# A change to a kernel

A Trainium2 kernel in Tile for eight cores. Each change is traced through the code before it is run; then its result is given, and at the end why.

## The inputs

From the reference program:

~~~python
kernel_name = 'mk_early_fusion_d1_tok_img1024_r4_7d7561'
~~~

The reference program's inputs, by name, type and shape, before any split over the cores:

~~~text
x: bfloat16 [32, 3, 224, 224]
txt: bfloat16 [32, 128, 256]
L0_tok_W_embed: bfloat16 [768, 256]
L0_tok_b_embed: bfloat16 [256]
L0_tok_pos_embed: bfloat16 [1, 196, 256]
L0_attn_Wq: bfloat16 [8, 32, 32]
L0_attn_Wk: bfloat16 [8, 32, 32]
L0_attn_Wv: bfloat16 [8, 32, 32]
L0_attn_W1: bfloat16 [256, 256]
L0_attn_W2: bfloat16 [256, 256]
L0_attn_gn_w: bfloat16 [256]
L0_attn_gn_b: bfloat16 [256]
L0_ffn_gate_w: bfloat16 [8, 256]
L0_ffn_w1: bfloat16 [8, 256, 1024]
L0_ffn_w2: bfloat16 [8, 1024, 256]
~~~

## The kernel

This version passes the check below.

~~~python
import ml_dtypes
import numpy as np
from concourse import bass, mybir
BF = mybir.dt.bfloat16
F32 = mybir.dt.float32
I32 = mybir.dt.int32
ALU = mybir.AluOpType
ACTF = mybir.ActivationFunctionType
AX = mybir.AxisListType
T = 108
NTOK = 324
K_SLOTS = 81
D = 256
E = 8
LN_EPS = 1e-5
GROUPS = [[0], [1], [2], [3]]
WIN = 6
ORDER = None
SLOTS = 11
C_ID, C_BD, C_QG, C_KG, C_IOTA, C_MASK, C_SEL = 0, 128, 256, 904, 1552, 1876, 2524
C_END = 2740
I_TOK, I_HI, I_OR, I_LO, I_END = 0, 3, 51, 99, 180
def input_shard_spec():
    eight = ("core_a", "core_b", "hbm")
    return {"x": (eight, None, None, None), "txt": (eight, None, None)}
def _constants():
    heads = 8
    lin = np.linspace(np.log(1.0 / 512.0), np.log(1.0 / 32.0), heads)
    gam = (1.0 - np.exp(lin)).astype(np.float32).astype(np.float64)
    c = np.zeros((128, C_END), np.float64)
    c[:, C_ID : C_ID + 128] = np.eye(128)
    q = np.arange(128)
    c[:, C_BD : C_BD + 128] = (q[:, None] // 32) == (q[None, :] // 32)
    tok = np.arange(NTOK)
    for hf in range(2):
        h = hf * 4 + q // 32
        c[:, C_QG + hf * NTOK : C_QG + (hf + 1) * NTOK] = gam[h][:, None] ** tok[None, :]
        c[:, C_KG + hf * NTOK : C_KG + (hf + 1) * NTOK] = gam[h][:, None] ** -tok[None, :].astype(np.float64)
    c[:, C_IOTA : C_IOTA + NTOK] = tok[None, :] - 162
    slot = np.arange(E * K_SLOTS)
    c[:, C_MASK : C_MASK + E * K_SLOTS] = (q[:, None] % E) == (slot[None, :] // K_SLOTS)
    for i in range(2):
        c[8 * i : 8 * i + 8, C_SEL + i * T : C_SEL + (i + 1) * T] = 1.0
    return c.astype(np.float32).astype(ml_dtypes.bfloat16)
def _int_constants():
    c = np.zeros((T, I_END), np.int32)
    tok = np.arange(T)[:, None] + T * np.arange(3)[None, :]
    c[:, I_TOK : I_TOK + 3] = (tok - 162).astype(np.float32).view(np.int32)
    c[:, I_HI : I_HI + 48] = ~0x1FF
    c[:, I_OR : I_OR + 48] = np.repeat(511 - tok, 16, axis=1)
    c[:, I_LO : I_LO + K_SLOTS] = 0x1FF
    return c
def bcast(ap, dim, n):
    a = ap.unsqueeze(dim)
    shape = list(a.shape)
    shape[dim] = n
    return a.broadcast_to(shape)
def backwards(ap):
    (ps, pn), (s, n) = ap.ap
    return bass.AP(ap.tensor, ap.offset + s * (n - 1), [[ps, pn], [-s, n]])
def kernel(tc, ins, outs):
    nc = tc.nc
    out = outs[0]
    x, txt = ins["x"], ins["txt"]
    const_dram = nc.inline_tensor(_constants(), name="consts")
    iconst_dram = nc.inline_tensor(_int_constants(), name="iconsts")
    ident32_dram = nc.inline_tensor(np.eye(128, dtype=np.float32), name="ident32")
    V, A, P, G = nc.vector, nc.scalar, nc.tensor, nc.gpsimd
    from contextlib import ExitStack
    with ExitStack() as st:
        cp = st.enter_context(tc.sbuf_pool(name="cp", bufs=1))
        wk = st.enter_context(tc.sbuf_pool(name="wk", bufs=2))
        gp = st.enter_context(tc.sbuf_pool(name="gp", bufs=2))
        xp = st.enter_context(tc.sbuf_pool(name="xp", bufs=4))
        sp = st.enter_context(tc.sbuf_pool(name="sp", bufs=SLOTS))
        sm = st.enter_context(tc.sbuf_pool(name="sm", bufs=3))
        pp = st.enter_context(tc.psum_pool(name="pp", bufs=8))
        def bank(dt=F32):
            return pp.tile([128, 512 if dt == F32 else 1024], dt, tag="bank", name="bank")
        con = cp.tile([128, C_QG], BF, name="con")
        gam = cp.tile([128, C_IOTA - C_QG], BF, name="gam")
        iota_t = cp.tile([T, NTOK], BF, name="iota_t")
        rout = cp.tile([16, C_END - C_MASK], BF, name="rout")
        wemb = cp.tile([96, 8, D], BF, name="wemb")
        xs = [None] * 4
        hs = [None] * 4
        def slot():
            return sp.tile([128, 4096], BF, name="slot", tag="slot")
        def load_x(b):
            t = xp.tile([128, 3264], BF, name="xt", tag="xt")[0:96]
            for gi in range(2):
                for c in range(3):
                    w = 224 - 8 * gi
                    dst = t[48 * gi + 16 * c : 48 * gi + 16 * c + 16, 0:3136].rearrange("p (y w) -> p y w", y=14)
                    src = x[b, c, :, 8 * gi :].rearrange("(y p) w -> p y w", p=16)
                    nc.sync.dma_start(out=dst[:, :, 0:w], in_=src)
            xs[b] = t
        def load_txt(b):
            h = cp.tile([T, 3, D], BF, name=f"h{b}")
            nc.sync.dma_start(out=h[88:108, 1], in_=txt[b, 0:20, :])
            nc.sync.dma_start(out=h[:, 2], in_=txt[b, 20:128, :])
            hs[b] = h
        we = ins["L0_tok_W_embed"].rearrange("(cp g i) e -> g cp i e", g=2, i=8)
        for gi in range(2):
            nc.scalar.dma_start(out=wemb[48 * gi : 48 * gi + 48], in_=we[gi])
        nc.scalar.dma_start(out=con[:], in_=const_dram[:, 0:C_QG])
        load_x(0)
        pos = cp.tile([T, 2, D], BF, name="pos")
        pe = ins["L0_tok_pos_embed"]
        nc.scalar.dma_start(out=pos[:, 0], in_=pe[0, 0:T, :])
        nc.scalar.dma_start(out=pos[0:88, 1], in_=pe[0, T:196, :])
        nc.scalar.dma_start(out=gam[:], in_=const_dram[:, C_QG:C_IOTA])
        bemb = cp.tile([T, D], BF, name="bemb")
        G.dma_start(out=bemb[:], in_=ins["L0_tok_b_embed"][:].unsqueeze(0).broadcast_to([T, D]))
        V.tensor_add(pos[:, 0], pos[:, 0], bemb[:])
        V.tensor_add(pos[0:88, 1], pos[0:88, 1], bemb[0:88])
        def load_w(name, src, shape, q):
            t = cp.tile(shape, BF, name=name)
            q.dma_start(out=t[:], in_=src)
            return t
        qkv = []
        for nm in ("Wq", "Wk", "Wv"):
            qkv.append(
                load_w(nm, ins["L0_attn_" + nm].rearrange("(f h) d e -> (h d) f e", f=2), [128, 2, 32], G)
            )
        wq, wkk, wv = qkv
        w1g = load_w("w1g", ins["L0_attn_W1"].rearrange("(f p) e -> p f e", p=128), [128, 2, D], G)
        w2f = load_w("w2f", ins["L0_attn_W2"].rearrange("(f p) e -> p f e", p=128), [128, 2, D], G)
        gate8 = load_w("gate8", ins["L0_ffn_gate_w"][:, :], [E, D], G)
        gn16 = cp.tile([128, 2, 2], BF, name="gn16")
        G.dma_start(out=gn16[:, 0], in_=ins["L0_attn_gn_w"].rearrange("(f p) -> p f", p=128))
        G.dma_start(out=gn16[:, 1], in_=ins["L0_attn_gn_b"].rearrange("(f p) -> p f", p=128))
        ident32 = cp.tile([128, 128], F32, name="ident32")
        G.dma_start(out=ident32[:], in_=ident32_dram[:, :])
        icon = cp.tile([T, I_END], I32, name="icon")
        G.dma_start(out=icon[:], in_=iconst_dram[:, :])
        G.dma_start(out=iota_t[:], in_=const_dram[0:T, C_IOTA : C_IOTA + NTOK])
        G.dma_start(out=rout[:], in_=const_dram[0:16, C_MASK:C_END])
        mhalf = cp.tile([T, 8], F32, name="mhalf")
        G.memset(mhalf[:], -0.5)
        topws = []
        for i in range(len(GROUPS)):
            t = cp.tile([48, 162], F32, name=f"topw{i}")
            G.memset(t[:], 0.0)
            topws.append(t)
        gn = cp.tile([128, 2, 2], F32, name="gn")
        G.tensor_scalar(gn[:], gn16[:], 2.0, None, op0=ALU.mult)
        w2g = cp.tile([128, 2, D], BF, name="w2g")
        V.tensor_scalar(w2g[:], w2f[:], 0.5, None, op0=ALU.mult)
        load_txt(0)
        load_x(1)
        load_txt(1)
        for b in (2, 3):
            load_x(b)
            load_txt(b)
        wslots = [slot() for _ in range(E)]
        w1s = [None] * E
        w2s = [None] * E
        for e in range(E):
            w1s[e] = wslots[e][:, 0:2048].rearrange("p (f n) -> p f n", f=2)
            w2s[e] = wslots[e][:, 2048:4096].rearrange("p (f n) -> p f n", f=8)
        def load_expert(e):
            for w, src in ((w1s[e], ins["L0_ffn_w1"][e]), (w2s[e], ins["L0_ffn_w2"][e])):
                ld = nc.sync.dma_start(out=w, in_=src.rearrange("(f p) n -> p f n", p=128))
                if e >= SLOTS - 8:
                    tc.add_manual_dep(
                        ld.ins,
                        marks[3].ins.name,
                        mybir.DependencyInfo(mybir.DependencyClass.NoSync, mybir.DependencyReason.DATA),
                        reason="the batches take their slots first",
                    )
        ident = con[:, C_ID : C_ID + 128]
        bd = con[:, C_BD : C_BD + 128]
        iota = iota_t[:]
        qgam = gam[:, 0 : 2 * NTOK].rearrange("p (f n) -> p f n", f=2)
        kgam = gam[:, 2 * NTOK : 4 * NTOK].rearrange("p (f n) -> p f n", f=2)
        wT = cp.tile([32, 2, 2, 128], BF, name="wT")
        ps = bank(BF)
        for i, w in enumerate((wq, wkk)):
            for f in range(2):
                P.transpose(ps[0:32, (i * 2 + f) * 128 : (i * 2 + f + 1) * 128], w[:, f, :], ident)
        V.tensor_copy(wT[:].rearrange("p a b c -> p (a b c)"), ps[0:32, 0:512])
        abd = cp.tile([128, 2, 128], BF, name="abd")
        ps = bank()
        for f in range(2):
            P.matmul(ps[:, f * 128 : (f + 1) * 128], lhsT=wT[:, 0, f], rhs=wT[:, 1, f], start=True, stop=True)
        V.tensor_mul(abd[:], ps[:, 0:256].rearrange("p (f n) -> p f n", f=2), bcast(bd, 1, 2))
        vsum = cp.tile([128, 2], F32, name="vsum")
        V.tensor_reduce(vsum[:], wv[:], axis=AX.X, op=ALU.add)
        V.tensor_scalar_mul(vsum[:], vsum[:], 1.0 / 32.0)
        wvc = cp.tile([128, 2, 32], BF, name="wvc")
        V.tensor_sub(wvc[:], wv[:], bcast(vsum[:], 2, 32))
        wvbd = cp.tile([128, 2, 128], BF, name="wvbd")
        for f in range(2):
            V.tensor_mul(
                wvbd[:, f].rearrange("p (h e) -> p h e", h=4),
                bd.rearrange("p (h e) -> p h e", h=4),
                bcast(wvc[:, f], 1, 4),
            )
        gwT = cp.tile([128, 2, E], BF, name="gwT")
        ps = bank(BF)
        for f in range(2):
            P.transpose(ps[:, f * 8 : f * 8 + 8], gate8[:, f * 128 : (f + 1) * 128], ident[0:E, 0:E])
        V.tensor_copy(gwT[:].rearrange("p f e -> p (f e)"), ps[:, 0:16])
        def wide(full):
            return T if full else 128
        def transposed(src, t):
            t = t.rearrange("p (f n) -> p f n", f=2)
            ps = bank(BF)
            for f in range(2):
                for c in range(3):
                    P.transpose(
                        ps[:, f * NTOK + c * T : f * NTOK + (c + 1) * T],
                        src[:, c, f * 128 : (f + 1) * 128],
                        ident[0:T, 0:T],
                    )
            A.copy(t, ps[:, 0 : 2 * NTOK].rearrange("p (f n) -> p f n", f=2))
            return t
        def layernorm(src, dst):
            stt = sm.tile([T, 3, 6], F32, name="bnst", tag="bnst")
            mv = sm.tile([T, 3, 2], F32, name="mv", tag="mv")
            rstd = sm.tile([T, 3], F32, name="rstd", tag="rstd")
            for c in (2, 0, 1):
                V.bn_stats(stt[:, c], src[:, c])
            for c in (2, 0, 1):
                V.bn_aggr(mv[:, c], stt[:, c])
            G.tensor_scalar(rstd[:], mv[:, :, 1], LN_EPS, None, op0=ALU.add)
            G.tensor_tensor(rstd[:], rstd[:], mhalf[:, 0:3], op=ALU.pow)
            yield 2.8
            for c in range(3):
                V.tensor_scalar(
                    dst[:, c], src[:, c], mv[:, c, 0:1], rstd[:, c : c + 1], op0=ALU.subtract, op1=ALU.mult
                )
            yield 1.0
        att = {}
        marks = {}
        marks_name = [None]
        def attention(b):
            xt, h = xs[b], hs[b]
            ps = bank()
            for c in range(2):
                for i in range(8):
                    o = 16 * T * c + i
                    n = 128 if c == 0 else 88
                    P.matmul(
                        ps[0:n, c * D : (c + 1) * D],
                        lhsT=xt[:, o : o + 16 * (n - 1) + 1 : 16],
                        rhs=wemb[:, i],
                        start=i == 0,
                        stop=False,
                    )
                k = T if c == 0 else 88
                P.matmul(ps[0:n, c * D : (c + 1) * D], lhsT=ident[0:k, 0:n], rhs=pos[0:k, c], start=False, stop=True)
            A.copy(h[:, 0], ps[0:T, 0:D])
            A.copy(h[0:88, 1], ps[0:88, D : 2 * D])
            yield 3.0
            s1, s2 = slot(), slot()
            pT = s1[0:T, 0 : 24 * T]
            xk = s1[:, 2592:3240].rearrange("p (f n) -> p f n", f=2)
            qT = s1[:, 3240:3888].rearrange("p (f n) -> p f n", f=2)
            xn = s2[0:T, 0:768].rearrange("p (c d) -> p c d", c=3)
            v = s2[0:T, 768:1536].rearrange("p (c d) -> p c d", c=3)
            rc = s2[0:T, 1536:2304]
            sl = s2[:, 2304:2952].rearrange("p (f n) -> p f n", f=2)
            yield from layernorm(h, xn)
            xT = transposed(xn, s2[:, 2952:3600])
            xTf = s2[:, 2952:3600]
            yield 1.5
            xq = wk.tile([128, 2, NTOK], BF, name="xq", tag="xq")
            V.tensor_mul(xq[:], xT[:, :, 0:NTOK], qgam)
            marks_name[0] = xk.name
            G.tensor_tensor(xk[:, :, 0:NTOK], xT[:, :, 0:NTOK], kgam, op=ALU.mult)
            for f in range(2):
                ps = bank()
                P.matmul(ps[:, 0:NTOK], lhsT=abd[:, f], rhs=xq[:, f], start=True, stop=True)
                A.copy(qT[:, f, 0:NTOK], ps[:, 0:NTOK])
            yield 0.8
            for cs in ((0, 1), (2,)):
                ps = bank()
                for c in cs:
                    for f in range(2):
                        n = wide(f and c == 2)
                        P.matmul(
                            ps[0:n, (c % 2) * D + f * 128 : (c % 2) * D + (f + 1) * 128],
                            lhsT=xk.rearrange("p f n -> p (f n)")[:, f * NTOK + c * T : f * NTOK + c * T + n],
                            rhs=wvbd[:, f],
                            start=True,
                            stop=True,
                        )
                n = len(cs)
                if n == 2:
                    A.copy(v[:, 0:2].rearrange("p c d -> p (c d)"), ps[0:T, :])
                else:
                    V.tensor_copy(v[:, 2], ps[0:T, 0:D])
            yield 0.6
            def blk(r, c, f):
                return (r * 6 + c * 2 + f) * T
            for cs in ((0, 1), (2,)):
                pss = [bank() for _ in range(4)]
                for ci, c in enumerate(cs):
                    for f in range(2):
                        for r in range(4):
                            o, n = f * NTOK + c * T, wide(f and c == 2)
                            P.matmul(
                                pss[r][0:n, (ci * 2 + f) * T : (ci * 2 + f + 1) * T],
                                lhsT=xTf[32 * r : 32 * r + 32, o : o + n],
                                rhs=qT[32 * r : 32 * r + 32, f, c * T : (c + 1) * T],
                                start=True,
                                stop=True,
                                tile_position=(32 * r, 0),
                            )
                nblk = 2 * len(cs)
                for r in range(4):
                    dst = pT[:, blk(r, cs[0], 0) : blk(r, cs[0], 0) + nblk * T]
                    A.copy(dst, pss[r][0:T, 0 : nblk * T])
                    d3 = dst.rearrange("p (k n) -> p k n", k=nblk)
                    G.affine_select(
                        d3, d3, [[0, nblk], [1, T]], ALU.is_ge, 0.0, base=0, channel_multiplier=-1
                    )
                yield 0.8
            th = wk.tile([128, 2, NTOK], BF, name="th", tag="th")
            for f in range(2):
                ps = bank()
                for kf in range(2):
                    P.matmul(
                        ps[:, 0:NTOK],
                        lhsT=w1g[:, kf, f * 128 : (f + 1) * 128],
                        rhs=xT[:, kf, 0:NTOK],
                        start=kf == 0,
                        stop=kf == 1,
                    )
                A.activation(th[:, f], ps[:, 0:NTOK], ACTF.Tanh, scale=0.5)
                V.scalar_tensor_tensor(sl[:, f], th[:, f], 1.0, ps[:, 0:NTOK], op0=ALU.add, op1=ALU.mult)
            sbd = wk.tile([128, 2, 2, 128], BF, name="sbd", tag="sbd")
            pst = bank()
            for f in range(2):
                for s in range(2):
                    for c in range(s + 1):
                        P.matmul(
                            pst[:, (f * 2 + s) * 128 : (f * 2 + s + 1) * 128],
                            lhsT=xn[:, c, f * 128 : (f + 1) * 128],
                            rhs=v[:, c, f * 128 : (f + 1) * 128],
                            start=c == 0,
                            stop=c == s,
                        )
            V.tensor_mul(
                sbd[:].rearrange("p a b n -> p (a b) n"), pst[:].rearrange("p (k n) -> p k n", k=4), bcast(bd, 1, 4)
            )
            yield 2.5
            sq = wk.tile([T, 3 * D], BF, name="sq", tag="sq")
            for cs in ((0, 1), (2,)):
                ret = bank()
                for c in cs:
                    for f in range(2):
                        o = (c % 2) * D + f * 128
                        if c:
                            n, q0 = wide(f and c == 2), 3240 + f * NTOK + c * T
                            P.matmul(
                                ret[0:n, o : o + 128],
                                lhsT=s1[:, q0 : q0 + n],
                                rhs=sbd[:, f, c - 1],
                                start=True,
                                stop=False,
                                skip_group_check=True,
                            )
                        for r in range(4):
                            p0 = blk(r, c, f)
                            n = wide(f and c == 2)
                            P.matmul(
                                ret[0:n, o + 32 * r : o + 32 * r + 32],
                                lhsT=pT[:, p0 : p0 + n],
                                rhs=v[:, c, f * 128 + 32 * r : f * 128 + 32 * r + 32],
                                start=c == 0,
                                stop=True,
                                skip_group_check=True,
                            )
                n = len(cs) * D
                A.activation(sq[:, cs[0] * D : cs[0] * D + n], ret[0:T, 0:n], ACTF.Square)
                A.copy(rc[:, cs[0] * D : cs[0] * D + n], ret[0:T, 0:n])
            yield 2.2
            ss = sm.tile([T, 24], F32, name="ss", tag="ss")
            V.tensor_reduce(ss[:], sq[:].rearrange("p (k n) -> p k n", n=32), axis=AX.X, op=ALU.add)
            yield 0.9
            V.tensor_scalar(ss[:], ss[:], 1.0 / 32.0, LN_EPS, op0=ALU.mult, op1=ALU.add)
            yield 0.25
            rs = sm.tile([T, 24], F32, name="rs", tag="rs")
            tmp = sm.tile([T, 24], F32, name="rtmp", tag="rtmp")
            V.tensor_scalar(rs[:].bitcast(I32), ss[:].bitcast(I32), -0.5, 1597463007.0, op0=ALU.mult, op1=ALU.add)
            yield 0.25
            for _ in range(2):
                V.tensor_mul(tmp[:], rs[:], rs[:])
                yield 0.25
                V.scalar_tensor_tensor(tmp[:], tmp[:], -0.5, ss[:], op0=ALU.mult, op1=ALU.mult)
                yield 0.25
                V.scalar_tensor_tensor(rs[:], tmp[:], 1.5, rs[:], op0=ALU.add, op1=ALU.mult)
                yield 0.25
            rn = wk.tile([T, 3, D], BF, name="rn", tag="rn")
            V.tensor_mul(
                rn[:].rearrange("p c (h n) -> p (c h) n", n=32),
                rc.rearrange("p (k n) -> p k n", n=32),
                bcast(rs[:], 2, 32),
            )
            yield 1.0
            oT = wk.tile([128, 2 * NTOK], BF, name="oT", tag="oT")
            prt = bank(BF)
            rT = wk.tile([128, 2, NTOK], BF, name="rT", tag="rT")
            for f in range(2):
                for c in range(3):
                    P.transpose(
                        prt[:, f * NTOK + c * T : f * NTOK + (c + 1) * T],
                        rn[:, c, f * 128 : (f + 1) * 128],
                        ident[0:T, 0:T],
                    )
                A.activation(
                    rT[:, f], prt[:, f * NTOK : (f + 1) * NTOK], ACTF.Identity,
                    bias=gn[:, 1, f : f + 1], scale=gn[:, 0, f : f + 1],
                )
                V.tensor_tensor(oT[:, f * NTOK : (f + 1) * NTOK], sl[:, f], rT[:, f], op=ALU.add)
            yield 2.0
            for cs in ((0, 1), (2,)):
                ph = bank()
                for c in cs:
                    o = (c % 2) * D
                    n = wide(c == 2)
                    P.matmul(ph[0:n, o : o + D], lhsT=ident[0:T, 0:n], rhs=h[:, c], start=True, stop=False)
                    for f in range(2):
                        q0 = f * NTOK + c * T
                        P.matmul(
                            ph[0:n, o : o + D], lhsT=oT[:, q0 : q0 + n], rhs=w2g[:, f],
                            start=False, stop=f == 1,
                        )
                n = len(cs)
                if n == 2:
                    A.copy(h[:, 0:2].rearrange("p c d -> p (c d)"), ph[0:T, :])
                else:
                    V.tensor_copy(h[:, 2], ph[0:T, 0:D])
            yield 2.0
            xn2 = gp.tile([T, 3, D], BF, name="xn2", tag="xn2", bufs=4)
            yield from layernorm(h, xn2)
            xT2 = transposed(xn2, wk.tile([128, 2 * NTOK], BF, name="xT2", tag="xT2")[:])
            yield 1.5
            pz = bank()
            for c in range(3):
                for f in range(2):
                    P.matmul(
                        pz[0:T, c * E : (c + 1) * E],
                        lhsT=xT2[:, f, c * T : (c + 1) * T],
                        rhs=gwT[:, f],
                        start=f == 0,
                        stop=f == 1,
                    )
            z = pz[0:T, 0:24].rearrange("p (c e) -> p c e", e=E)
            mx = sm.tile([T, 3], F32, name="mx", tag="mx")
            V.tensor_reduce(mx[:], z, axis=AX.X, op=ALU.max)
            zz = sm.tile([T, 3, E], F32, name="zz", tag="zz", bufs=4)
            V.tensor_sub(zz[:], z, bcast(mx[:], 2, E))
            zf = zz[:].rearrange("p c e -> p (c e)")
            A.activation(zf, zf, ACTF.Exp)
            yield 1.5
            V.tensor_reduce(mx[:], zz[:], axis=AX.X, op=ALU.add)
            yield 0.25
            V.reciprocal(mx[:], mx[:])
            yield 0.25
            V.tensor_mul(zz[:], zz[:], bcast(mx[:], 2, E))
            yield 0.25
            V.tensor_scalar(zf, zf, 1e-30, None, op0=ALU.max)
            yield 0.25
            att[b] = (xn2, zz)
        dis = {}
        def route(gi):
            g = GROUPS[gi]
            n = len(g) * E
            key = sm.tile([T, 3, n], F32, name="key", tag="key", bufs=2)
            for i, b in enumerate(g):
                V.tensor_tensor(
                    key[:, :, i * E : (i + 1) * E].bitcast(I32),
                    att[b][1][:].bitcast(I32),
                    icon[:, I_HI : I_HI + 24].rearrange("p (c e) -> p c e", e=E),
                    op=ALU.bitwise_and,
                )
            yield 0.25
            V.tensor_tensor(
                key[:].bitcast(I32),
                key[:].bitcast(I32),
                icon[:, I_OR : I_OR + 48].rearrange("p (c e) -> p c e", c=3)[:, :, 0:n],
                op=ALU.bitwise_or,
            )
            yield 0.3
            ps = bank()
            for c in range(3):
                P.transpose(ps[0:n, c * T : (c + 1) * T], key[:, c], ident32[0:T, 0:T])
            w = topws[gi]
            A.copy(w[0:n], ps[0:n, 0:162])
            V.tensor_copy(w[32 : 32 + n], ps[0:n, 162:NTOK])
            yield 1.5
            m = gp.tile([48, 88], F32, name="m", tag="m")
            for r in range(11):
                m8 = m[:, 8 * r : 8 * r + 8]
                V.max(m8, w[:])
                yield 0.4
                if r < 10:
                    V.match_replace(w[:], m8, w[:], -1.0)
                    yield 0.4
            rb = gp.tile([16, K_SLOTS], F32, name="rb", tag="rb")
            V.tensor_copy(rb[0:n], backwards(m[32 : 32 + n, 0:K_SLOTS]))
            yield 0.3
            V.tensor_tensor(rb[0:n], rb[0:n], m[0:n, 0:K_SLOTS], op=ALU.max)
            yield 0.3
            lo = gp.tile([16, 2, K_SLOTS], I32, name="lo", tag="lo")
            V.tensor_tensor(lo[0:n, 0], rb[0:n].bitcast(I32), icon[0:n, I_LO : I_LO + K_SLOTS], op=ALU.bitwise_and)
            V.tensor_tensor(
                lo[0:n, 1],
                rb[0:n].bitcast(I32),
                bcast(icon[0:n, I_HI : I_HI + 1], 1, K_SLOTS).squeeze(2),
                op=ALU.bitwise_and,
            )
            yield 0.3
            gib = gp.tile([16, 2, K_SLOTS], BF, name="gib", tag="gib")
            V.tensor_scalar(gib[0:n, 0], lo[0:n, 0], -1.0, 349.0, op0=ALU.mult, op1=ALU.add)
            V.tensor_copy(gib[0:n, 1], lo[0:n, 1].bitcast(F32))
            yield 0.3
            zt = gp.tile([16, 2, E * K_SLOTS], BF, name="zt", tag="zt", bufs=1)
            for k in range(2):
                V.tensor_tensor(
                    zt[0:n, k].rearrange("p (e j) -> p e j", e=E),
                    bcast(gib[0:n, k], 1, E),
                    rout[0:n, 0 : E * K_SLOTS].rearrange("p (e j) -> p e j", e=E),
                    op=ALU.mult,
                )
            yield 0.6
            for i, b in enumerate(g):
                xn2 = att[b][0]
                sel = rout[0:n, C_SEL - C_MASK + i * T : C_SEL - C_MASK + (i + 1) * T]
                ib = gp.tile([T, E * K_SLOTS], BF, name="ib", tag="ib", bufs=1)
                for a in range(2):
                    ps = bank()
                    P.matmul(ps[0:T, 0:324], lhsT=sel, rhs=zt[0:n, 0, a * 324 : (a + 1) * 324], start=True, stop=True)
                    A.copy(ib[:, a * 324 : (a + 1) * 324], ps[0:T, 0:324])
                ps = bank()
                for k in range(2):
                    for w6 in range(WIN):
                        o = k * WIN + w6
                        P.matmul(
                            ps[0:T, o : o + 1], lhsT=zt[0:n, k, w6 * T : (w6 + 1) * T], rhs=sel[:, 0:1],
                            start=True, stop=True,
                        )
                col = gp.tile([T, 2 * WIN], F32, name="col", tag="col")
                V.tensor_copy(col[:], ps[0:T, 0 : 2 * WIN])
                yield 1.3
                s = gp.tile([T, 3, E * K_SLOTS], BF, name="onehot", tag="onehot", bufs=1)
                for c in range(3):
                    V.tensor_scalar(
                        s[:, c], ib[:], icon[:, I_TOK + c : I_TOK + c + 1].bitcast(F32), None, op0=ALU.is_equal
                    )
                yield 1.0
                hold = xp.tile([128, 3264], BF, name="xt", tag="xt")
                gt = hold[0:T, 0 : WIN * NTOK]
                xin = hold[:, 1964:3260].rearrange("p (f e j) -> p f e j", f=2, e=E)
                for a in range(2):
                    for f in range(2):
                        ps = bank()
                        for c in range(3):
                            P.matmul(
                                ps[:, 0:324],
                                lhsT=xn2[:, c, f * 128 : (f + 1) * 128],
                                rhs=s[:, c, a * 324 : (a + 1) * 324],
                                start=c == 0,
                                stop=c == 2,
                            )
                        A.copy(xin[:, f, a * 4 : a * 4 + 4].rearrange("p e j -> p (e j)"), ps[:, 0:324])
                        yield 0.4
                dis[b] = (gt, xin)
                for w6 in range(WIN):
                    V.tensor_scalar(
                        gt[:, w6 * NTOK : (w6 + 1) * NTOK], iota, col[:, w6 : w6 + 1], col[:, WIN + w6 : WIN + w6 + 1],
                        op0=ALU.is_equal, op1=ALU.mult,
                    )
                    yield 0.1
        def ffn(b):
            gt, xin = dis[b]
            h2 = hs[b]
            y = gp.tile([T, WIN, D], BF, name="y", tag="y", bufs=1)
            yT = gp.tile([128, 2, E * K_SLOTS], BF, name="yT", tag="yT")
            def up(e, hT, q):
                ps = bank()
                for k in range(4):
                    fo = q * 4 + k
                    for f in range(2):
                        P.matmul(
                            ps[:, k * K_SLOTS : (k + 1) * K_SLOTS],
                            lhsT=w1s[e][:, f, fo * 128 : (fo + 1) * 128],
                            rhs=xin[:, f, e],
                            start=f == 0,
                            stop=f == 1,
                        )
                A.activation(hT[:, q * 4 * K_SLOTS : (q + 1) * 4 * K_SLOTS], ps[:, 0 : 4 * K_SLOTS], ACTF.Gelu)
            def down(e, hT):
                ps = bank()
                for f in range(2):
                    for fo in range(8):
                        P.matmul(
                            ps[:, f * K_SLOTS : (f + 1) * K_SLOTS],
                            lhsT=w2s[e][:, fo, f * 128 : (f + 1) * 128],
                            rhs=hT[:, fo * K_SLOTS : (fo + 1) * K_SLOTS],
                            start=fo == 0,
                            stop=fo == 7,
                        )
                A.copy(
                    yT[:, :, e * K_SLOTS : (e + 1) * K_SLOTS],
                    ps[:, 0 : 2 * K_SLOTS].rearrange("p (f j) -> p f j", f=2),
                )
            def flip(w6):
                ps = bank(BF)
                for f in range(2):
                    P.transpose(ps[0:T, f * 128 : (f + 1) * 128], yT[:, f, w6 * T : (w6 + 1) * T], ident)
                V.tensor_copy(y[:, w6], ps[0:T, 0:D])
            flips = {2: 0, 3: 1, 4: 2, 6: 3, 7: 4, 8: 5}
            prev = None
            for e in range(E + 2):
                hT = None
                if e < E:
                    hT = wk.tile([128, E * K_SLOTS], BF, name="hT", tag="hT", bufs=3)
                    up(e, hT, 0)
                    yield 0.35
                    up(e, hT, 1)
                    yield 0.35
                if prev is not None:
                    down(e - 1, prev)
                    yield 0.66
                if e - 1 in flips:
                    flip(flips[e - 1])
                    yield 0.13
                prev = hT
            outt = gp.tile([T, 3, D], BF, name="outt", tag="outt")
            ov = out[:, :, :].rearrange("(r b) (c p) d -> p r b c d", r=8, c=3)
            for c in range(3):
                po = bank()
                for w6 in range(WIN):
                    o = w6 * NTOK + c * T
                    n = wide(c == 2)
                    P.matmul(po[0:n, 0:D], lhsT=gt[:, o : o + n], rhs=y[:, w6], start=w6 == 0, stop=w6 == WIN - 1)
                V.tensor_tensor(outt[:, c], po[0:T, 0:D], h2[:, c], op=ALU.add)
                yield 0.8
                step("S", lambda c=c: send(b, c, outt), (outt,))
        def send(b, c, outt):
            ov = out[:, :, :].rearrange("(r b) (c p) d -> p r b c d", r=8, c=3)
            recv = gp.tile([T, 8, D], BF, name="recv", tag="recv")
            with tc.collective(replica_groups=[list(range(8))], shared_outs=[recv[:]], sems=1) as cc:
                (rs,) = cc.sems
                inc = cc.remote_dma_broadcast_einops(recv[:], outt[:, c], remote_sem=rs, repeat="R p f -> S p R f")
                cc.wait_inc(rs, inc, acquire=[recv[:]])
            nc.sync.dma_start(out=ov[:, :, b, c], in_=recv[:])
        steps = []
        stream = [None]
        def step(engine, fn, args):
            steps.append((stream[0], engine, fn, args))
        class Recorder:
            def __init__(self, engine, letter):
                self.engine, self.letter = engine, letter
            def __getattr__(self, name):
                method = getattr(self.engine, name)
                def record(*args, **kw):
                    step(self.letter, lambda: method(*args, **kw), args + tuple(kw.values()))
                return record
        V, A, P, G = (Recorder(e, l) for e, l in ((nc.vector, "V"), (nc.scalar, "A"), (nc.tensor, "P"), (nc.gpsimd, "G")))
        def record(name, gen):
            stream[0] = name
            for _ in gen:
                pass
        for b in range(4):
            record(f"A{b}", attention(b))
        for gi in range(len(GROUPS)):
            record(f"R{gi}", route(gi))
        for b in range(4):
            record(f"F{b}", ffn(b))
        units = []
        bank_of = None
        for s, l, fn, args in steps:
            key = (s, args[0].name) if l == "P" else None
            if key is None or key != bank_of:
                units.append((s, l, []))
            bank_of = key
            units[-1][2].append((fn, args))
        Eng = mybir.EngineType
        loads = list(range(E))
        manual = {Eng.PE, Eng.Activation, Eng.DVE, Eng.Pool}
        with tc.manual_schedule(engines=manual) if ORDER else ExitStack():
            for u in ORDER or range(len(units)):
                s, l, ops = units[u]
                while loads and (loads[0] < SLOTS - 8 or marks.get(3)):
                    load_expert(loads.pop(0))
                for fn, args in ops:
                    i = fn()
                    if s == "A3" and l == "G" and args[0].name == marks_name[0]:
                        marks[3] = i
~~~

## The check

Each version is built for the chip and then run in the instruction-level simulator with its race detector on. The run must end, and the outputs must be finite and agree with the reference within bounds. A version can fail by a data race, a semaphore race, a deadlock, NaN or inf, wrong values, a read of memory that it has not written, or a refusal by the build. The simulator fills memory that was never written with NaN and refuses most reads of bytes that still belong to an earlier tile. Tile gives a tile its slot at its first write; tiles of one tag take their slots in the order in which the code first writes them, while other ready work may be reordered; a deadlock over slots is found when the kernel is built. The race detector takes semaphore waits and drains, with what follows from them, as order. Queue order serves between TensorE's matmuls and transposes, except in the row-tile case below; on another engine it does not order a compute instruction's write after an earlier compute instruction's read, whatever the distance. It also counts as data races, when nothing orders them, two engines on one PSUM bank and 32-partition quadrant, reads included; two matmuls from different row tiles of one tiling mode into one bank and quadrant; and two Pool instructions in which different Q7 cores both read or both write the same 16 partitions, the cores being counted from each operand's start partition. A wait on an engine's compute instruction covers its earlier compute instructions. Most reads of SBUF or PSUM bytes last written under another tensor's name are refused, padding included.

## Change 1, to the kernel above

~~~diff
--- before.py
+++ after.py
@@ -15,7 +15,49 @@
 LN_EPS = 1e-5
 GROUPS = [[0], [1], [2], [3]]
 WIN = 6
-ORDER = None
+ORDER = [
+    3, 102, 201, 0, 14, 1, 2, 4, 15, 5, 99, 6, 7, 8, 9, 300, 10, 11, 12, 113, 17, 100,
+    13, 16, 101, 114, 103, 198, 104, 105, 106, 107, 108, 109, 18, 110, 20, 199, 22, 111, 19, 116, 112, 24,
+    212, 21, 115, 297, 23, 25, 202, 200, 213, 203, 204, 205, 206, 207, 208, 26, 117, 298, 119, 27, 121, 301,
+    118, 209, 123, 28, 120, 210, 311, 122, 124, 215, 211, 29, 35, 214, 31, 33, 30, 44, 36, 47, 32, 38,
+    40, 50, 34, 42, 216, 45, 218, 37, 220, 48, 46, 39, 217, 41, 49, 219, 125, 43, 221, 51, 299, 222,
+    312, 52, 302, 223, 126, 55, 303, 68, 304, 53, 305, 127, 128, 306, 54, 134, 307, 56, 130, 58, 129, 57,
+    143, 69, 131, 146, 308, 132, 59, 71, 309, 314, 135, 60, 74, 310, 72, 61, 313, 137, 62, 76, 139, 63,
+    75, 133, 89, 64, 65, 91, 141, 136, 149, 66, 90, 138, 67, 315, 317, 140, 144, 142, 319, 147, 70, 316,
+    73, 77, 318, 321, 145, 320, 224, 78, 225, 79, 227, 80, 226, 81, 229, 82, 83, 148, 233, 228, 231, 150,
+    84, 234, 242, 230, 236, 322, 238, 245, 85, 240, 151, 243, 246, 154, 244, 232, 152, 167, 248, 86, 235, 87,
+    153, 237, 88, 239, 92, 155, 247, 323, 241, 324, 93, 249, 156, 332, 325, 94, 168, 157, 326, 170, 328, 95,
+    173, 158, 327, 96, 159, 171, 97, 160, 329, 98, 161, 330, 396, 175, 162, 397, 174, 163, 188, 331, 164, 398,
+    165, 333, 190, 166, 189, 250, 334, 399, 253, 335, 169, 251, 400, 266, 336, 172, 337, 341, 401, 252, 176, 344,
+    338, 402, 254, 347, 177, 339, 255, 403, 340, 178, 267, 404, 342, 179, 269, 345, 272, 405, 180, 270, 181, 406,
+    182, 274, 256, 183, 273, 287, 184, 289, 407, 288, 257, 343, 408, 185, 409, 186, 410, 187, 411, 191, 412, 192,
+    413, 193, 258, 346, 414, 194, 415, 195, 348, 416, 349, 196, 417, 197, 352, 259, 418, 350, 365, 453, 419, 454,
+    260, 351, 420, 455, 261, 421, 353, 456, 262, 422, 354, 263, 423, 366, 457, 424, 458, 425, 368, 426, 371, 459,
+    369, 427, 428, 373, 460, 372, 429, 430, 432, 434, 431, 461, 386, 264, 433, 462, 388, 435, 265, 387, 436, 437,
+    438, 463, 439, 447, 464, 441, 448, 440, 465, 443, 449, 442, 466, 445, 450, 444, 467, 624, 451, 446, 626, 468,
+    625, 452, 628, 627, 469, 630, 268, 629, 632, 470, 631, 271, 471, 634, 275, 633, 636, 472, 635, 638, 276, 637,
+    473, 277, 640, 639, 474, 642, 278, 641, 644, 475, 643, 279, 280, 476, 646, 648, 281, 645, 355, 650, 282, 649,
+    652, 283, 651, 477, 647, 654, 478, 656, 653, 655, 658, 479, 657, 284, 660, 480, 659, 285, 481, 662, 482, 664,
+    661, 483, 663, 666, 484, 665, 485, 668, 667, 486, 487, 286, 489, 669, 290, 491, 488, 356, 291, 670, 357, 490,
+    492, 358, 672, 292, 359, 671, 493, 674, 673, 494, 495, 676, 678, 293, 675, 677, 294, 504, 496, 295, 679, 505,
+    498, 296, 506, 497, 510, 500, 507, 499, 511, 508, 502, 509, 501, 360, 512, 680, 361, 503, 682, 693, 362, 513,
+    681, 683, 695, 514, 694, 697, 363, 515, 696, 684, 364, 698, 687, 516, 685, 517, 690, 686, 688, 518, 699, 367,
+    519, 701, 691, 700, 689, 520, 703, 370, 702, 521, 705, 704, 374, 707, 692, 706, 522, 375, 709, 523, 708, 711,
+    376, 710, 713, 524, 712, 377, 525, 715, 717, 714, 378, 716, 719, 526, 718, 721, 379, 380, 527, 720, 381, 528,
+    723, 382, 725, 722, 529, 727, 724, 726, 530, 729, 728, 383, 531, 731, 384, 733, 730, 532, 735, 732, 734, 533,
+    737, 736, 385, 534, 739, 389, 535, 738, 741, 390, 740, 536, 743, 537, 391, 742, 538, 392, 745, 539, 747, 540,
+    744, 393, 746, 394, 541, 749, 542, 751, 748, 395, 750, 544, 567, 546, 752, 548, 545, 568, 543, 753, 547, 549,
+    550, 569, 551, 756, 570, 552, 561, 553, 571, 562, 555, 572, 554, 563, 557, 573, 556, 564, 559, 574, 558, 565,
+    759, 575, 560, 566, 576, 762, 754, 764, 577, 763, 755, 766, 757, 765, 768, 578, 767, 760, 770, 769, 579, 758,
+    580, 772, 771, 581, 774, 773, 582, 776, 775, 583, 761, 778, 584, 777, 780, 585, 779, 782, 586, 781, 587, 784,
+    786, 588, 783, 788, 785, 589, 787, 790, 789, 590, 591, 792, 794, 791, 592, 796, 793, 795, 593, 798, 594, 797,
+    595, 800, 596, 802, 597, 799, 598, 599, 804, 803, 806, 600, 805, 801, 601, 603, 807, 605, 602, 808, 604, 606,
+    810, 809, 607, 812, 811, 608, 609, 814, 816, 618, 813, 619, 620, 610, 817, 621, 612, 622, 611, 623, 614, 815,
+    613, 616, 615, 818, 820, 617, 831, 819, 821, 833, 832, 835, 834, 822, 836, 825, 823, 824, 828, 826, 837, 829,
+    839, 827, 838, 841, 840, 843, 842, 830, 845, 844, 847, 846, 849, 848, 851, 850, 853, 855, 852, 854, 857, 856,
+    859, 858, 861, 863, 860, 862, 865, 864, 867, 866, 869, 871, 868, 870, 873, 872, 875, 874, 877, 876, 879, 878,
+    881, 880, 883, 885, 882, 884, 887, 889, 886, 888, 890, 891, 894, 892, 893, 897, 895, 898, 896, 899,
+]
 SLOTS = 11
 C_ID, C_BD, C_QG, C_KG, C_IOTA, C_MASK, C_SEL = 0, 128, 256, 904, 1552, 1876, 2524
 C_END = 2740
@@ -676,7 +718,7 @@
         units = []
         bank_of = None
         for s, l, fn, args in steps:
-            key = (s, args[0].name) if l == "P" else None
+            key = (s, args[0].name if fn is None or len(args) < 6 else "rows") if l == "P" else None
             if key is None or key != bank_of:
                 units.append((s, l, []))
             bank_of = key
~~~

### Trace

**Step 1. The hunks.**
- Hunk 1 turns `ORDER = None` into an explicit list of unit numbers. It touches the call order of every recorded unit, so every tile first written by those units (`slot`, `bank`, `xq`, `rn`, `oT`, `xn2`, `xT2`, `hT` among them), and it enables `tc.manual_schedule(engines=manual)` for four engines.
- Hunk 2 changes the grouping key of TensorE steps. A step with six or more arguments gets `(s, "rows")`, so consecutive such steps share a unit whatever bank they write.

**Step 2. Which steps the new key touches.** `record` passes `args + tuple(kw.values())`. A plain `P.matmul(ps, lhsT=, rhs=, start=, stop=)` has 5 arguments and a transpose has 3. The score matmul adds `tile_position`, making 6; the `ret` matmul adds `skip_group_check`, making 6. For `cs=(0,1)` the score loop's 16 matmuls over four banks become one unit, ended by `A.copy(dst, ...)`, whose key is None. The `ret` matmuls of one `cs` already shared one bank, so they stay one unit. The order inside a unit is the recorded order, and each row tile r still has its own bank `pss[r]`. The hunk moves no instruction by itself.

**Step 3. Numbering the units of one attention stream.**
- 0: embedding matmuls. 1, 2: `A.copy` into `h`.
- 3, 4, 5: `bn_stats` for c = 2, 0, 1. 6 to 8: `bn_aggr`. 9, 10: two G steps. 11 to 13: `V.tensor_scalar(dst[:, c], ...)`, which writes `xn`.
- 14: the transposes of `xn`. 15: `A.copy(t, ...)` into `xT`. 16: `xq`. 17: `xk`.
- 18 to 21: two matmul and copy pairs. 22 to 25: `v`. 26: scores; 27 to 34: four A, G pairs; 35 to 43: the same for c = 2.
- 44 to 49: `th`, `sl`. 50, 51: `sbd`. 52 to 57: `ret`. 58 to 66: statistics. 67: `rn`.
- 68 and 71: transposes of `rn`. 69, 72: `rT`. 70, 73: `oT`. 74: `ph` for c = 0, 1; 75: A copy; 76, 77: c = 2.
- 78 to 88: second layernorm, with 86 to 88 writing `xn2`. 89, 90: its transposes and the copy to `xT2`. 91: `pz`. 92 to 98: softmax.

That is 99 units. Route has 57: 2 V, P, A, V, 21 for top-k, 8 up to `zt`, 5 P/A steps, `col`, 3 one-hot, 8 for `xin`, 6 for `gt`. Ffn has 32 + 16 + 12 + 9 = 69. The total is 4·(99 + 57 + 69) = 900, and the list runs through 0 to 899. The starts 99, 198, 297, 396, 453, 510, 567, 624, 693, 762, 831 agree with the list: `3, 102, 201` are the text-chunk `bn_stats` of batches 0 to 2, which need only loads. So the list fits the numbering, and the count raises no fault.

**Step 4. What the list order means.** The loop is `for u in ORDER or range(len(units))`, then `for fn, args in ops: i = fn()`. The instruction comes into being at `fn()`, so the list is the program order over all engines, not merely an order per queue. A read called before its writer has no writer behind it; the later write becomes a write after that read. Does the list keep every writer before its reader?

**Step 5. First trip, batch 0.** The list begins `3, 102, 201, 0, 14, 1, 2, 4, 15, 5, 99, 6, 7, 8, 9, 300, 10, 11, 12, 113, 17, 100, 13, 16`. Unit 14 is the fifth call. It executes `P.transpose(ps[...], src[:, c, ...], ident[0:T, 0:T])` with `src = xn`, that is `s2[0:T, 0:768]`. The writers of `xn` are 11, 12 and 13, called far later. Could another line fill those bytes under that name earlier? `s2` comes from `slot()`, a fresh tile; its other views are `v` (units 23, 25), `rc` (54, 57), `sl` (46, 49) and `xT` (15), all after 14. No DMA writes it. At unit 14 tile `s2` therefore has no write at all, hence not even a slot.

Unit 14 may be misnumbered by one or two: unit 0's neighbours decide. 1 and 2 are the copies into `h`, and 14 precedes even those, so any computation at that number from the parts of `h` that they write would also be too early. The numbering doubt does not rescue the read.

**Step 6. Middle trips.** Batch 1: 113 = 99 + 14 is called before 100, the copy into `h`, and before 110 to 112, the writers of its `xn`. Batch 2: 212 precedes 200 and 209 to 211. Batch 3: 311 precedes 299 and 308 to 310. The pattern repeats in each stream.

Later in batch 0, `303, 68, 304, 53` calls 68, which reads `rn`, before 67. `60, 74` calls 74, which reads `oT`, before 70 and 73. `133, 89, 64, 65, 91` calls 89 before 86 to 88 wrote `xn2`, and 91 before 90 wrote `xT2`. These too are fresh tiles on their first use.

**Step 7. The last streams.** Route: 396, 397, 398, then 399 and 400 keep their order, and 430 follows 429. Ffn: 624 needs `xin` expert 0 from 440 and 442, both earlier; 632 follows 625 and 627; the end runs `890, 891, 894, 892, 893`. These hold, so the inversion sits with TensorE running ahead in attention.

**Step 8. Loads and slots.** Experts 0 to 2 load before the first unit (`loads[0] < SLOTS - 8`, 3), and the other five after `marks[3]`, set by unit 314 (the `xk` step of A3). Three plus eight batch slots make eleven. This count closes.

**Step 9. Can a semaphore or queue mend step 5?** The dependencies come from accesses in trace order. Unit 11 traced after 14 can only be made to wait for 14. The Trainium skill, in "TensorE: Matmul & The Clock Gate", states that MATMULs start and complete in program order, so 14 does not slip behind 18, which needs `xq`. Nothing puts `xn`'s values before the transpose.

**Step 10. Weighing.** The read of `s2` in unit 14 before any write is certain on every schedule and is met first. A builder may show it as a tile without a slot, or as a slot cycle with the later write; the printed lines do not settle the message. If it got past the build, the bytes would be unwritten. The forecast is a failure as a read of never-written memory, with a build-time deadlock as the lesser alternative.

Verdict before the run: it reads memory that it has not written, or goes out of bounds (chance of passing: 8 in 100).

### Result

The version produced NaN or inf.

~~~text
concourse.bass_interp.WorkerFailure: Worker process crashed during simulation: 1 (exit code 1), 2 (exit code 1), 3 (exit code 1), 4 (exit code 1), 5 (exit code 1), 6 (exit code 1), 7 (exit code 1), 8 (exit code 1)
Worker 1 raised bass_rust.NonfiniteError: bank_245 has 82944 nan elements, 100%
(The other workers' errors are in this exception's `raised`, and on stderr.)
~~~

## Trying a fix

Steps 5 and 6 found this fault. The 82944 elements of bank_245 equal 128 x 648, the region that `A.copy(t, ps[:, 0 : 2 * NTOK]...)` reads in `transposed`; 100% nan fits transposes whose whole source was unwritten. Every stream must call its writers before their readers, including the later inversions named in step 6.

~~~diff
--- before.py
+++ after.py
@@ -725,8 +725,14 @@
             units[-1][2].append((fn, args))
         Eng = mybir.EngineType
+        place = {u: i for i, u in enumerate(ORDER or range(len(units)))}
+        reach, turn = {}, []
+        for u, (s, _, _) in enumerate(units):
+            reach[s] = max(reach.get(s, 0), place[u])
+            turn.append((reach[s], u))
+        turn.sort()
         loads = list(range(E))
         manual = {Eng.PE, Eng.Activation, Eng.DVE, Eng.Pool}
         with tc.manual_schedule(engines=manual) if ORDER else ExitStack():
-            for u in ORDER or range(len(units)):
+            for _, u in turn:
                 s, l, ops = units[u]
                 while loads and (loads[0] < SLOTS - 8 or marks.get(3)):
~~~

Each unit now keeps its place in ORDER unless a lower unit of its own stream stands later; then it waits for that one. Writers thus precede readers inside every stream, while the list still interleaves the streams, and each R stream starts after its A stream. The new risk is slots: score units hold four banks, but their windows do not overlap between batches, so eight banks should suffice. A hidden trouble with manual_schedule or the collectives remains possible. Chance of passing: 79 in 100.

The patched version passed the check.

The run confirms that calling each writer before its readers ends the NaN, and that the new call order meets no slot deadlock; the patched version was not run on a chip. The patch cures the fault but adds more order than needed: unit 3, which needs only a load, is now called only after units 0 to 2. A narrower mend would move the late writers within `ORDER`. The `rows` hunk stays, though no run tested it alone.

## Why change 1 failed

`i = fn()` runs at each list entry, so `ORDER` is the program order over all engines. The rule, that a read called before its writer has no writer behind it, comes from the code. With `ORDER = None`, recorded order put each writer first and protected the transposes.

On a chip, harm too (not run): the transposes would take whatever bytes the slot held, and the layernorm result would never reach `xT`.

The trace in hindsight. The forecast was right in its cause: the read of `xn` before any write happened, and it surfaced as NaN in the bank rather than as a refusal. Step 5 decided it, on step 4's point that `i = fn()` fixes program order. Step 7's conclusion that the inversion sits in attention proved false: its sampled pairs hold, but in R2 unit 548 reads both halves of `zt` before 543 writes the second, and in F1 and F3 the last flips, 751 and 889, read expert 7's columns of `yT` before their copies 748 and 886. The result settles step 10's doubt: the build went through, with no slot cycle, and the simulator ran. Step 5's doubt about misnumbering closes by the count of step 3. The patched version keeps the list and still puts these inversions and those of step 6 right, because it calls each stream's units in recorded order.

To carry over. When a hand-made unit list replaces recorded order and each entry traces its instruction on the spot, check the list as one sequence: every writer must precede its reader, and every overwrite must follow the readers of the old value, across engines and not only within each engine's queue.
